# A change to a kernel

A Trainium2 kernel in raw Bass. Each change is traced through the code before it is run; then its result is given, and at the end why.

## The inputs

From the reference program:

~~~python
kernel_name = 'mk_prb_d1_jaxref_r4_4aa810'
~~~

The reference program's inputs, by name, type and shape:

~~~text
L0_attn_hidden_states: float32 [4, 1024, 512]
L0_attn_Wq: float32 [512, 2048]
L0_attn_bq: float32 [2048]
L0_attn_Wcmp: float32 [512, 1]
L0_attn_bcmp: float32 [1]
L0_attn_Wk: float32 [512, 128]
L0_attn_bk: float32 [128]
L0_attn_Wv: float32 [512, 128]
L0_attn_bv: float32 [128]
L0_attn_Wlk: float32 [512, 2048]
L0_attn_blk: float32 [2048]
L0_attn_Wlv: float32 [512, 2048]
L0_attn_blv: float32 [2048]
L0_attn_qn_w: float32 [128]
L0_attn_kn_w: float32 [128]
L0_attn_Wo: float32 [2048, 512]
L0_attn_bo: float32 [512]
L0_ffn_input2: float32 [512, 512]
L0_ffn_scale: float32 []
L0_ffn_scale1: float32 []
~~~

## The kernel

This version passes the check below. Parts that the changes do not touch are left out, as marked.

~~~python
from contextlib import ExitStack
import concourse.bass as bass
from concourse import mybir
F32 = mybir.dt.float32
F32R = mybir.dt.float32r
BF16 = mybir.dt.bfloat16
F8 = mybir.dt.float8e4
ALU = mybir.AluOpType
ACT = mybir.ActivationFunctionType
NB, SEQ, HID, NH, D = 4, 1024, 512, 16, 128
NT = SEQ // 128
KT = HID // 128
# ... lines 13 to 18 stand in the diff
RMS_EPS = 128 * 1e-6
SQD = float(D) ** 0.5
XR, QR = 4, 2
C_ID, C_MK, C_MG, C_SEL, C_M32, C_N = 0, 128, 512, 640, 672, 704
AHEAD = 9
FIRST_TILES = 7
FIRST, LAST = -AHEAD, NU + 6
SIGNALS = (
# ... lines 27 to 33 stand in the diff
    "d_a0 d_a1 d_a2 d_a3 d_a4 d_a5 d_a6 d_a7 d_o0 d_o1 d_o2 d_o3 d_o4 d_o5 d_o6 d_o7"
).split()
def units_of(u):
    return [u] if u % 8 == 0 else [u - 1, u] if u % 2 == 0 else [u, u - 1]
def width(u):
    return 32 * (u % 8 + 1)
def nloc(u):
    return 128 if u % 8 == 0 else 256
# ... lines 42 to 47 left out
def tile_base(t):
    return t - AHEAD if t < 8 else 14 + 6 * (t - 8) if t < 16 else 64 * (t // 8 - 1) + 9 + 7 * (t % 8)
LAGS = {"stats": (0, 0, 0), "power": (0, 0, 0), "norm": (1, 1, 1), "turn": (2, 2, 3), "hi": (2, 2, 3), "lo": (2, 2, 3),
        "max": (2, 2, 3), "ew": (3, 3, 4), "wm": (3, 3, 4), "et": (3, 4, 8), "park": (3, 3, 4)}
BLOCK_LAGS = {"kv": (4, 5, 7), "put": (4, 5, 7), "rope": (5, 5, 7), "turn": (6, 7, 9), "hi": (6, 7, 9), "lo": (6, 7, 9)}
def tile_at(s, stage):
    for t in range(NTT):
        early = 2 if stage == "et" and t >= 8 and t % 8 == 7 else 0
        if tile_base(t) + LAGS[stage][min(t // 4, 2)] - early == s:
            return t
    return None
def block_at(s, stage):
    for k in range(NTT // 4):
        late = 2 if k >= 2 and k % 2 == 0 else 0
        if tile_base(4 * k + 3) + BLOCK_LAGS[stage][min(k, 2)] + late == s:
# ... lines 63 to 70 stand in the diff
def ffn_at(s, lag):
    for t in range(NTT):
        if ffn_base(t) + lag == s:
            return t
    return None
def weight_chunks():
# ... lines 77 to 84 left out
CHUNKS = weight_chunks()
# ... lines 86 to 93 left out
def build(nc, x, Wq, bq, Wcmp, bcmp, Wk, bk, Wv, bv, Wlk, blk, Wlv, blv, qnw, knw, Wo, bo,
# ... lines 95 to 100 left out
    with ctx:
        S = {name: ctx.enter_context(nc.semaphore("s_" + name)) for name in SIGNALS}
        xh = sb("xh", [128, NT, KT, 128], F32R)
        xl = sb("xl", [128, NT, KT, 128], F32R)
        xsh = sb("xsh", [128, KT, 128], F32R)
        xsl = sb("xsl", [128, KT, 128], F32R)
        ini = sb("ini", [128, 2, 512])
        wr = sb("wr", [128, 2, 512])
        wh = sb("wh", [128, 2, KT, 768], F32R)
        wl = sb("wl", [128, 2, KT, 768], F32R)
        woh = sb("woh", [128, 2, 512], F32R)
        wol = sb("wol", [128, 2, 512], F32R)
        acc = sb("acc", [128, NT, 512])
# ... lines 114 to 119 left out
        tA = sb("tA", [128, 2, NT, 64])
        tB = sb("tB", [128, 2, NT, 64])
        cA = sb("cA", [128, 2, 64])
        cB = sb("cB", [128, 2, 64])
        wqk = sb("wqk", [128, 64])
        P = sb("P", [128, 2, 2, 512])
# ... lines 126 to 140 left out
        a8 = sb("a8", [128, 4, 512], F8)
        b8 = sb("b8", [128, 4, 512], F8)
# ... lines 143 to 145 left out
        w2q = sb("w2q", [128, KT, 512], BF16)
        et = sb("et", [128, KT, 128])
        wkv = sb("wkv", [128, KT, 256])
# ... lines 149 to 151 left out
        wcb = sb("wcb", [128, 512])
        bob = sb("bob", [128, 512])
        br = sb("br", [128, 2, 2, 2, 128])
        cst = sb("cst", [128, C_N])
        minus1 = sb("minus1", [128, 128])
        junk = sb("junk", [128, 128], BF16)
# ... lines 158 to 165 stand in the diff
        eg = sb("eg", [128, 2, 128])
        wm = sb("wm", [128, 32])
        sm = sb("sm", [128, 16])
        smt = sb("smt", [128, 2, 12])
        st = sb("st", [128, 2, 12])
        mh = sb("mh", [128, 4])
# ... lines 172 to 179 left out
        isc = sb("isc", [128, 5])
        bcm = sb("bcm", [128, 1])
        wrow = P[:, 1, 0, 0:256]
# ... lines 183 to 185 left out
        bS2 = ctx.enter_context(nc.psum_tensor("bS", [128, 2, 512], F32))
# ... lines 187 to 195 left out
            return ap.bitcast(F32)
        def rows(t):
            return acc[:, t, :] if t < 8 else ini[:, t % 2, :]
        def rows_loaded(e, t):
            if t < 8:
                e.wait_ge(S["d_a%d" % t], 16)
# ... lines 202 to 208 stand in the diff
            p = 2 - u % 2
            return w[:, :, 0:p + 1:p, :]
        def logits_of(t):
            return (bY if t >= FIRST_TILES else bS[1])[:, 0:128]
        def out_of(u):
            return bQK if u == NU - 1 else bY
# ... lines 215 to 230 left out
        def weights_there(e, gi, parts):
            if gi < NG:
                e.wait_ge(S["split"], w_index(gi, parts[-1]) + 1)
            else:
                e.wait_ge(S["d_%s%d" % ("q" if parts[0] == 0 else "v", gi % 2)], 32 * len(parts) * (gi // 2 - 3))
        def wo_there(e, gi):
            if gi < NG:
                e.wait_ge(S["wolo"], o_index(gi, 1) + 1)
            else:
                e.wait_ge(S["d_h"], 64 * (gi - NG + 1))
        def run_sync(e):
            def load_chunk(q):
                kind, gi, c, _ = CHUNKS[q]
# ... lines 244 to 251 left out
                if kind == "o":
# ... lines 253 to 267 left out
            def keep_wo(gi, c):
                e.wait_ge(S["wolo"], o_index(gi, c) + 1)
                e.dma_start(kepto[gi, c, 0], f32(woh[:, c, :])).then_inc(S["d_ko"], 16)
                e.dma_start(kepto[gi, c, 1], f32(wol[:, c, :])).then_inc(S["d_ko"], 16)
            def fetch_w(gi, c):
# ... lines 273 to 277 left out
                landed = S["d_%s%d" % ("q" if c < 4 else "v", gi % 2)]
                for n, half in enumerate(w_halves(gi, c)):
                    e.dma_start(f32(half), kept_of(gi % NG, c, n)).then_inc(landed, 16)
            def fetch_wo(gi):
                e.wait_ge(S["wo"], 8 * gi)
                e.wait_ge(S["d_ko"], 16 * 4 * NG)
                for c in range(2):
                    e.dma_start(f32(woh[:, c, :]), kepto[gi % NG, c, 0]).then_inc(S["d_h"], 16)
                    e.dma_start(f32(wol[:, c, :]), kepto[gi % NG, c, 1]).then_inc(S["d_h"], 16)
            def load_bias(gi):
                g = gi % NG
                if gi >= 2:
                    e.wait_ge(S["raw"], 8 * (gi - 1))
                for j, w in enumerate((bq, blk)):
                    for h in range(2):
                        o = g * 256 + h * 128
                        src = w[o:o + 128].rearrange("(a d) -> a d", a=1).broadcast_to([128, 128])
# ... lines 295 to 314 stand in the diff
                e.wait_ge(S["init"], ffn_pos(t) + 1)
                e.dma_start(inis[t], ini[:, t % 2, :]).then_inc(S["d_is"], 16)
            def park_x(t):
                e.wait_ge(S["lo_x"], t + 1)
                e.dma_start(xs[t, 0], pair(f32(xsh[:, :, :]))).then_inc(S["d_xs"], 16)
                e.dma_start(xs[t, 1], pair(f32(xsl[:, :, :]))).then_inc(S["d_xs"], 16)
            def fetch_x(t):
                u = t // 8 * 64 - 8 + t % 8
                e.wait_ge(S["qk"], u + 1)
                e.wait_ge(S["v"], u + 1)
                e.wait_ge(S["d_xs"], 32 * (t - 7))
                e.dma_start(pair(f32(xh[:, t % 8])), xs[t, 0]).then_inc(S["d_r%d" % (t % 8)], 16)
                e.dma_start(pair(f32(xl[:, t % 8])), xs[t, 1]).then_inc(S["d_r%d" % (t % 8)], 16)
            def store(u):
# ... lines 329 to 337 stand in the diff
                for n, w in enumerate((a8, b8)):
# ... lines 339 to 359 stand in the diff
            load_acc(2)
            load_chunk(0)
            load_chunk(1)
            load_acc(3)
            load_acc(4)
            e.dma_start(wkv[:, :, 0:128], Wk.rearrange("(k p) n -> p k n", p=128)).then_inc(S["d_kv"], 16)
            e.dma_start(wkv[:, :, 128:256], Wv.rearrange("(k p) n -> p k n", p=128)).then_inc(S["d_kv"], 16)
            e.dma_start(bkv[:, 0:128], bk.rearrange("(a n) -> a n", a=1)).then_inc(S["d_kv"], 16)
            e.dma_start(bkv[:, 128:256], bv.rearrange("(a n) -> a n", a=1)).then_inc(S["d_kv"], 16)
# ... lines 369 to 373 left out
            e.dma_start(wrow[:, 0:128], bc(qnw, 128)).then_inc(S["d_t"], 16)
            e.dma_start(wrow[:, 128:256], bc(knw, 128)).then_inc(S["d_t"], 16)
            e.dma_start(tA[:, 1], tabs[0]).then_inc(S["d_t"], 16)
            e.dma_start(tB[:, 1], tabs[1]).then_inc(S["d_t"], 16)
            e.dma_start(cA[:, :, :], ctabs[0]).then_inc(S["d_t"], 16)
            e.dma_start(cB[:, :, :], ctabs[1]).then_inc(S["d_t"], 16)
            load_chunk(4)
            load_chunk(5)
            load_bias(0)
            e.dma_start(bob[:, :], bc(bo, 512)).then_inc(S["d_3"], 16)
            e.dma_start(blT[:, :], blv.rearrange("(h d) -> d h", d=128),
                        allow_slow_non_contiguous=True).then_inc(S["d_3"], 16)
            qnext = 6
# ... lines 387 to 394 stand in the diff
                    park_x(tile_at(s, "park"))
                if u6 is not None and (u6 // 8) % 8 == 7 and s < NU:
                    store(u6)
                if u8 is not None and (u8 // 8) % 8 == 7 and u8 + 8 < NU:
                    load_acc(u8 // 64 * 8 + 8 + u8 % 8)
                if u2 is not None and (u2 // 8) % 8 == 7 and u2 + 8 < NU:
# ... lines 401 to 404 left out
                for kind, gi, c, split_at in CHUNKS:
                    if kind == "w" and max(split_at, 0) + 2 == s:
                        keep(gi, c)
                    if kind == "o" and split_at + 2 == s:
                        keep_wo(gi, c)
                if s >= 56 and s % 8 < 6 and s // 8 + 1 < NU // 8:
                    fetch_w(s // 8 + 1, s % 8)
                if s % 8 == 6 and 0 < s // 8 + 1 < NU // 8:
                    load_bias(s // 8 + 1)
# ... lines 414 to 426 stand in the diff
                    load_ini(t)
            for u in range(NU - 7, NU):
# ... lines 429 to 435 stand in the diff
                if u < 8:
                    e.wait_ge(S["lo_x"], u + 1)
                elif u // 8 % NG == 0:
                    e.wait_ge(S["d_r%d" % (u % 8)], 32 * (u // 64))
            def proj_qk(u, half):
# ... lines 441 to 447 left out
                for kt in (0, 1) if half == 0 else (2, 3):
                    a, al = xh[:, i, kt, :], xl[:, i, kt, :]
                    b, bl = wh[:, w, kt, 0:512], wl[:, w, kt, 0:512]
                    e.matmul(bQK[:, :], a, b, start=kt == 0, stop=False)
                    e.matmul(bQK[:, :], a, bl, start=False, stop=False)
                    last = e.matmul(bQK[:, :], al, b, start=False, stop=kt == 3)
                if half == 1:
                    last.then_inc(S["qk"], 1)
            def proj_v(u):
# ... lines 457 to 462 left out
                for kt in range(KT):
                    a, al = xh[:, i, kt, :], xl[:, i, kt, :]
                    b, bl = wh[:, w, kt, 512:768], wl[:, w, kt, 512:768]
                    e.matmul(bVC[:, 0:256], a, b, start=kt == 0, stop=False)
                    e.matmul(bVC[:, 0:256], a, bl, start=False, stop=False)
                    last = e.matmul(bVC[:, 0:256], al, b, start=False, stop=kt == KT - 1)
# ... lines 469 to 477 left out
            def scores(u, h):
                b, i, C = u // 64, u % 8, width(u)
                if h == 0:
                    e.wait_ge(S["lo_qk"], u + 1)
                    if u == 0:
                        e.wait_ge(S["eg"], FIRST_TILES)
                    if b == 0 and i % 4 == 0:
                        e.wait_ge(S["lo_ck"], i // 4 + 1)
# ... lines 486 to 496 left out
            def turn_p(u):
                nb = u % 8 // 4 + 1
                for h in range(2):
# ... lines 500 to 509 left out
                    for n in range(nb):
# ... lines 511 to 535 left out
            def out_proj(u, h):
# ... lines 537 to 549 left out
                if h == 1:
                    last.then_inc(S["wo"], 1)
                    free["Y"] = ("acc", u + 1)
            def turn_x(t):
                e.wait_ge(S["xn"], t + 1)
                if free["T"]:
                    e.wait_ge(S[free["T"][0]], free["T"][1])
                for kt in range(KT):
                    last = e.transpose(bT[:, kt * 128:(kt + 1) * 128], xt[:, t % XR, kt * 128:(kt + 1) * 128], ident)
                last.then_inc(S["xt"], 1)
                free["T"] = ("lo_x", t + 1)
            def logits(t):
                e.wait_ge(S["dg"], t + 1)
                if t >= FIRST_TILES:
                    e.wait_ge(S[free["Y"][0]], free["Y"][1])
                    free["Y"] = ("eg", t + 1)
                elif t:
                    e.wait_ge(S["eg"], t)
                e.matmul(logits_of(t), minus1[:, :], dg[:, :], start=True, stop=True).then_inc(S["bc"], 1)
            def entries(t):
                e.wait_ge(S["wm"], t + 1)
# ... lines 571 to 573 left out
                for kt in range(KT):
                    last = e.matmul(entries_of(t)[:, kt * 32:(kt + 1) * 32], xt[:, t % XR, kt * 128:(kt + 1) * 128], wm[:, :],
                                    start=True, stop=True)
                last.then_inc(S["et"], 1)
                free[bank] = ("put_et", t + 1)
            def entries_ffn(t, f):
                e.wait_ge(S["wm"], t + 1)
                e.wait_ge(S[free["T"][0]], free["T"][1])
                e.wait_ge(S["q8"], 4 + ffn_pos(f) + 1)
                e.wait_ge(S[free["Y"][0]], free["Y"][1])
                for kt in range(KT):
                    c = slice(kt * 128, (kt + 1) * 128)
                    m = e.matmul(entries_of(t)[:, kt * 32:(kt + 1) * 32], xt[:, t % XR, c], wm[:, :], start=True, stop=True)
                    if kt == KT - 1:
                        m.then_inc(S["et"], 1)
                    last = e.matmul(bY[:, :], q8[:, ffn_pos(f) % QR, c], w2q[:, kt, :], start=kt == 0, stop=kt == KT - 1)
                last.then_inc(S["ff"], 1)
                free["T"] = ("put_et", t + 1)
                free["Y"] = ("init", ffn_pos(f) + 1)
            def ckv(k):
                e.wait_ge(S["put_et"], 4 * k + 4)
                e.wait_ge(S[free["Y"][0]], free["Y"][1])
                if k == 0:
                    e.wait_ge(S["d_kv"], 16 * 4)
                    e.wait_ge(S["nb"], 1)
                for kt in range(KT):
                    e.matmul(bY[:, 0:256], et[:, kt, :], wkv[:, kt, :], start=kt == 0, stop=False)
                e.matmul(bY[:, 0:256], minus1[0:1, :], bkv[:, :], start=False, stop=True).then_inc(S["kv"], 1)
                free["Y"] = ("lo_cv", k + 1)
            def turn_ck(k):
                e.wait_ge(S["cks"], k + 1)
                e.wait_ge(S[free["T"][0]], free["T"][1])
                e.transpose(bT[:, 0:128], ckr[:, 0:128], ident).then_inc(S["ct"], 1)
                free["T"] = ("lo_ck", k + 1)
            def ffn(t):
                e.wait_ge(S["q8"], 4 + ffn_pos(t) + 1)
                e.wait_ge(S[free["Y"][0]], free["Y"][1])
                for kt in range(KT):
                    last = e.matmul(bY[:, :], q8[:, ffn_pos(t) % QR, kt * 128:(kt + 1) * 128], w2q[:, kt, :],
                                    start=kt == 0, stop=kt == KT - 1)
                last.then_inc(S["ff"], 1)
                free["Y"] = ("init", ffn_pos(t) + 1)
            e.wait_ge(S["d_c"], 16)
            for s in range(FIRST, 0):
# ... lines 618 to 620 left out
                if tile_at(s, "et") is not None:
                    entries(tile_at(s, "et"))
                if block_at(s, "kv") is not None:
                    ckv(block_at(s, "kv"))
            for s in range(NU):
# ... lines 626 to 628 left out
                if block_at(s, "turn") is not None:
                    turn_ck(block_at(s, "turn"))
# ... lines 631 to 635 left out
                if block_at(s, "kv") is not None:
                    ckv(block_at(s, "kv"))
                if tile_at(s, "et") is not None and ffn_at(s, 3) is not None:
                    entries_ffn(tile_at(s, "et"), ffn_at(s, 3))
                elif tile_at(s, "et") is not None:
                    entries(tile_at(s, "et"))
                elif ffn_at(s, 3) is not None:
                    ffn(ffn_at(s, 3))
# ... lines 644 to 687 left out
        def run_scalar(e):
# ... lines 689 to 701 left out
            def hi_p(u):
                nb = u % 8 // 4 + 1
# ... lines 704 to 706 left out
                e.activation(flat(pch[:, 0:nb]), bP[1][:, 0:nb * 256], ACT.Copy).then_inc(S["hi_p"], 1)
# ... lines 708 to 744 left out
            def hi_c(u):
# ... lines 746 to 748 left out
                if u == 0:
                    e.wait_ge(S["bl"], 1)
# ... lines 751 to 754 left out
            def hi_wo(q):
                gi, c = CHUNKS[q][1:3]
                e.wait_ge(S["d_w%d" % (q % 2)], 16 * LANDED[q])
                if gi >= 1:
                    e.wait_ge(S["wo"], 8 * gi)
                    e.wait_ge(S["d_ko"], 64 * gi)
                e.activation(woh[:, c, :], wr[:, q % 2, :], ACT.Copy).then_inc(S["wohi"], 1)
            def hi_x(t):
                e.wait_ge(S["xt"], t + 1)
                if t >= 9:
                    e.wait_ge(S["d_xs"], 32 * (t - 8))
# ... lines 766 to 775 stand in the diff
                e.activation(b8[:, slot8(t), :], bT[:, :], ACT.Copy, scale=isc[:, 2:3],
                             saturate=False).then_inc(S["b8"], 1)
            def cast_w2(kt):
                e.wait_ge(S["d_u%d" % (kt % 3)], 16 * (kt // 3 + 1))
# ... lines 780 to 786 stand in the diff
                e.wait_ge(S["wl"], t + 1)
                if t == 0:
                    e.wait_ge(S["d_c"], 16)
                if t >= 1:
                    e.wait_ge(S["bc"], t)
                e.activation(dg[:, :], ident, ACT.Copy, scale=smt[:, t % 2, 2:3]).then_inc(S["dg"], 1)
            def exp_w(t):
                e.wait_ge(S["eg"], t + 1)
                if t >= 2:
                    e.wait_ge(S["wm"], t - 1)
                e.activation(eg[:, t % 2, :], eg[:, t % 2, :], ACT.Exp, scale=-1.0, bias=smt[:, t % 2, 3:4], accum_out=smt[:, t % 2, 4:5])
                e.activation(smt[:, t % 2, 5:6], smt[:, t % 2, 2:3], ACT.Exp, bias=smt[:, t % 2, 3:4]).then_inc(S["ew"], 1)
            def put_et(t):
                e.wait_ge(S["et"], t + 1)
                if t >= 4:
                    e.wait_ge(S["kv"], t // 4)
                e.activation(et[:, :, (t % 4) * 32:(t % 4 + 1) * 32], entries_of(t).rearrange("p (k c) -> p k c", k=KT),
# ... lines 804 to 815 left out
            def hi_ck(k):
# ... lines 817 to 820 left out
                c = slice((k % 2) * 128, (k % 2 + 1) * 128)
                if b == 0:
                    dst = qkh[:, :, 3 + k % 2, :]
                    src = bT[:, 0:128].unsqueeze(1).broadcast_to([128, 2, 128])
# ... lines 825 to 827 left out
            e.dma_start(wcb[:, :], Wcmp.rearrange("n a -> a n").broadcast_to([128, 512])).then_inc(S["d_g"], 16)
            e.dma_start(bcm[:, :], bc(bcmp, 1)).then_inc(S["d_g"], 16)
            e.dma_start(isc[:, 0:1], bc(sc0, 1)).then_inc(S["d_s"], 16)
            e.dma_start(isc[:, 1:2], bc(sc1, 1)).then_inc(S["d_s"], 16)
            e.wait_ge(S["ones"], 1)
            e.activation(junk[:, 0:1], mh[:, 0:1], ACT.Exp)
            for s in range(FIRST, 0):
                if tile_at(s, "ew") is not None:
                    exp_w(tile_at(s, "ew"))
                if tile_at(s, "hi") is not None:
                    hi_x(tile_at(s, "hi"))
                    cast_x(tile_at(s, "hi"))
                if tile_at(s, "norm") is not None:
                    diagonal(tile_at(s, "norm"))
                if tile_at(s, "et") is not None:
                    put_et(tile_at(s, "et"))
                if block_at(s, "put") is not None:
                    put_kv(block_at(s, "put"))
            for s in range(NU):
# ... lines 847 to 849 left out
                if block_at(s, "hi") is not None:
                    hi_ck(block_at(s, "hi"))
                if tile_at(s, "hi") is not None:
                    hi_x(tile_at(s, "hi"))
                    cast_x(tile_at(s, "hi"))
                if block_at(s, "put") is not None:
                    put_kv(block_at(s, "put"))
                if tile_at(s, "et") is not None:
                    put_et(tile_at(s, "et"))
# ... lines 859 to 884 left out
                if s in W2_STEPS:
                    cast_w2(W2_STEPS.index(s))
# ... lines 887 to 911 left out
        def run_vector(e):
# ... lines 913 to 935 left out
            def neg_r(u):
                e.wait_ge(S["r4"], u + 1)
                e.tensor_scalar(ngr[:, u % 4], r4[:, u % 4, 0:4:2], -1.0, None, ALU.mult,
                                ALU.bypass).then_inc(S["ngr"], 1)
            def mask_cmp(u):
                d_ = bS2[:, :, 256 + width(u) - 32:256 + width(u)]
                e.wait_ge(S["s"], 2 * u + 2)
                e.tensor_tensor(d_, d_, cst[:, C_M32:C_M32 + 32].unsqueeze(1).broadcast_to([128, 2, 32]),
# ... lines 944 to 953 left out
            def neg_max(u):
# ... lines 955 to 960 left out
                else:
                    e.wait_ge(S["r4"], u + 1)
                    by, first, r = -1.0, ALU.mult, r4[:, u % 4, 0:4:2]
                e.scalar_tensor_tensor(out=nm[:, u % 4], in0=m, scalar=by, in1=r.unsqueeze(2).broadcast_to([128, 2, 2]),
                                       op0=first, op1=ALU.mult).then_inc(S["nm"], 1)
# ... lines 966 to 977 left out
            def sums(u):
                e.wait_ge(S["s8"], u + 1)
                e.wait_ge(S["el"], 2 * u + 2)
                e.tensor_scalar(rs[:, u % 4], su[:, u % 4], 1e-9, None, ALU.max, ALU.bypass).then_inc(S["rs0"], 1)
            def inverse(u):
                e.wait_ge(S["s8"], u + 1)
                e.wait_ge(S["el"], 2 * u + 2)
                if u % 8 == 0:
                    e.wait_ge(S["rs0"], u // 8 + 1)
# ... lines 987 to 994 left out
            def add_out(u):
                a = acc[:, u % 8, :]
                e.wait_ge(S["wo"], u + 1)
                if (u // 8) % 8 != 0:
                    e.wait_ge(S["acc"], u - 7)
                elif u < 64:
                    e.wait_ge(S["xn"], u + 1)
                else:
                    e.wait_ge(S["bo"], u // 64 * 8 + u % 8 - 7)
                e.tensor_tensor(a, out_of(u)[:, :], a, ALU.add).then_inc(S["acc"], 1)
# ... lines 1005 to 1008 left out
            def norm_stats(t):
                rows_loaded(e, t)
                if t >= 2:
                    e.wait_ge(S["xn"], t - 1)
                e.bn_stats(st[:, t % 2, 0:6], rows(t)).then_inc(S["bs"], 1)
                e.wait_ge(S["bs"], t + 1)
                e.bn_aggr(st[:, t % 2, 6:8], st[:, t % 2, 0:6]).then_inc(S["ba"], 1)
                e.wait_ge(S["ba"], t + 1)
                e.tensor_scalar(st[:, t % 2, 8:9], st[:, t % 2, 7:8], 1e-5, None, ALU.add, ALU.bypass).then_inc(S["xv"], 1)
            def normalise(t):
                xs = xt[:, t % XR, :]
# ... lines 1020 to 1026 stand in the diff
                if t >= 2:
                    e.wait_ge(S["ew"], t - 1)
                e.tensor_tensor_reduce(junkd[:, :], xs, wcb[:, :], 1.0, bcm[:, 0:1], ALU.mult, ALU.add,
                                       smt[:, t % 2, 2:3]).then_inc(S["wl"], 1)
            def lo_x(t):
                hi, lo = (xh[:, t], xl[:, t]) if t < 8 else (xsh[:, :, :], xsl[:, :, :])
                e.wait_ge(S["b8"], t + 1)
                if t >= 9:
                    e.wait_ge(S["d_xs"], 32 * (t - 8))
                e.tensor_tensor(pair(lo), bT[:, :], f32(pair(hi)), ALU.subtract).then_inc(S["lo_x"], 1)
            def group_max(t):
                e.wait_ge(S["bc"], t + 1)
                if t >= 2:
                    e.wait_ge(S["ew"], t - 1)
                e.tensor_tensor_reduce(eg[:, t % 2, :], logits_of(t), cst[:, C_MG:C_MG + 128], 1.0, -GONE, ALU.add, ALU.min,
                                       smt[:, t % 2, 3:4]).then_inc(S["eg"], 1)
            def excess(n):
                if n < KT:
                    e.wait_ge(S["c8"], n + 1)
# ... lines 1046 to 1056 stand in the diff
                e.tensor_scalar(qb[:, :], b, 120.0, -120.0, ALU.min, ALU.max).then_inc(S["qb"], 1)
                e.wait_ge(S["qb"], n + 1)
                e.tensor_tensor(qb[:, :], b, qb[:, :], ALU.subtract).then_inc(S["qd"], 1)
            def rejoin(n):
                dst = w2q[:, n, :] if n < KT else q8[:, (n - KT) % QR, :]
                e.wait_ge(S["qd"], n + 1)
                if n >= KT + QR:
                    e.wait_ge(S["ff"], n - KT - QR + 1)
                e.scalar_tensor_tensor(out=dst, in0=qb[:, :], scalar=2.0, in1=qa[:, :], op0=ALU.mult,
                                       op1=ALU.add).then_inc(S["qs"], 1)
            def weights4(t):
                e.wait_ge(S["ew"], t + 1)
                e.reciprocal(smt[:, t % 2, 10:11], smt[:, t % 2, 4:5]).then_inc(S["re"], 1)
                e.wait_ge(S["re"], t + 1)
                if t >= 1:
                    e.wait_ge(S["et"], t)
                e.tensor_scalar(wm[:, :], cst[:, C_SEL:C_SEL + 32], smt[:, t % 2, 10:11], smt[:, t % 2, 5:6], ALU.mult,
                                ALU.mult).then_inc(S["wm"], 1)
# ... lines 1075 to 1081 stand in the diff
                e.scalar_tensor_tensor(out=a, in0=bY[:, :], scalar=isc[:, 4:5], in1=a, op0=ALU.mult,
                                       op1=ALU.add).then_inc(S["init"], 1)
            def lo_p(u):
                n = (u % 8 // 4 + 1) * 256
                e.wait_ge(S["hi_p"], u + 1)
                nb = u % 8 // 4 + 1
                e.tensor_tensor(flat(pcl[:, 0:nb]), bP[1][:, 0:n], f32(flat(pch[:, 0:nb])),
                                ALU.subtract).then_inc(S["lo_p"], 1)
            def lo_cv(k):
                b = k // 2
                e.wait_ge(S["css"], k + 1)
                e.tensor_tensor(cvl[:, b % 2, k % 2, :], bY[:, 128:256], f32(cvh[:, b % 2, k % 2, :]),
                                ALU.subtract).then_inc(S["lo_cv"], 1)
            def rope_ck(k):
# ... lines 1096 to 1102 stand in the diff
                e.tensor_tensor(ckr[:, 64:128], ckr[:, 64:128], wqk[:, :], ALU.mult).then_inc(S["crest"], 1)
                e.wait_ge(S["cm"], k + 1)
                e.tensor_tensor(ckr[:, 0:64], ct[:, 0, :], ct[:, 1, :], ALU.add).then_inc(S["cadd"], 1)
                e.wait_ge(S["ckp"], k + 1)
                e.wait_ge(S["cadd"], k + 1)
                e.wait_ge(S["crest"], k + 1)
                e.tensor_scalar(ckr[:, 0:128], ckr[:, 0:128], sm[:, 14:15], None, ALU.mult,
                                ALU.bypass).then_inc(S["cks"], 1)
            def lo_ck(k):
                e.wait_ge(S["hi_ck"], k + 1)
                if k < 2:
                    lo, hi = qkl[:, :, 3 + k, :], qkh[:, :, 3 + k, :]
                    src = bT[:, 0:128].unsqueeze(1).broadcast_to([128, 2, 128])
                else:
                    c = slice((k % 2) * 128, (k % 2 + 1) * 128)
                    lo, hi, src = ckl[:, c], ckh[:, c], bT[:, 0:128]
                e.tensor_tensor(lo, src, f32(hi), ALU.subtract).then_inc(S["lo_ck"], 1)
            for s in range(FIRST, 0):
                if tile_at(s, "stats") is not None:
                    norm_stats(tile_at(s, "stats"))
                if s == FIRST + 1:
                    e.wait_ge(S["d_s"], 16 * 2)
                    e.tensor_scalar(isc[:, 2:4], isc[:, 0:2], 0.5, None, ALU.mult, ALU.bypass)
                    e.reciprocal(sm[:, 14:16], isc[:, 0:2]).then_inc(S["rsc"], 1)
                    e.wait_ge(S["rsc"], 1)
                    e.tensor_tensor(isc[:, 4:5], sm[:, 14:15], sm[:, 15:16], ALU.mult).then_inc(S["isc"], 1)
                if s == FIRST + 1:
                    e.wait_ge(S["d_g"], 16 * 2)
                if s == FIRST + 2:
                    e.wait_ge(S["d_c"], 16)
# ... lines 1133 to 1138 stand in the diff
                    normalise(tile_at(s, "norm"))
                if tile_at(s, "max") is not None:
                    group_max(tile_at(s, "max"))
# ... lines 1142 to 1149 stand in the diff
                    lo_ck(block_at(s, "lo"))
                if u2 is not None:
                    mask_max(u2, 0)
                    mask_cmp(u2)
                    max8(u2, 0)
                    mask_max(u2, 1)
# ... lines 1156 to 1162 left out
                if ffn_at(s, 3) is not None:
                    init(ffn_at(s, 3))
                if block_at(s, "put") is not None:
                    lo_cv(block_at(s, "put"))
# ... lines 1167 to 1194 left out
                if tile_at(s, "wm") is not None:
                    weights4(tile_at(s, "wm"))
                if block_at(s, "rope") is not None:
                    rope_ck(block_at(s, "rope"))
# ... lines 1199 to 1204 left out
                if ffn_at(s, 0) is not None:
                    excess(KT + ffn_pos(ffn_at(s, 0)))
                if ffn_at(s, 1) is not None:
                    rejoin(KT + ffn_pos(ffn_at(s, 1)))
                if s - 1 in W2_STEPS:
                    excess(W2_STEPS.index(s - 1))
                    rejoin(W2_STEPS.index(s - 1))
                if s == 0:
                    e.wait_ge(S["d_3"], 32)
                    e.tensor_scalar(blT[:, :], blT[:, :], 0.5, None, ALU.mult, ALU.bypass).then_inc(S["bl"], 1)
# ... lines 1215 to 1242 left out
        def run_gpsimd(e):
# ... lines 1244 to 1253 left out
            def power_ck(k):
                e.wait_ge(S["cke"], k + 1)
                e.tensor_tensor(sm[:, 14:15], sm[:, 13:14], mh[:, 0:1], ALU.pow).then_inc(S["ckp"], 1)
            def rope_rest(u):
                kr = raw[:, u % 2, :, 1, 64:128]
                e.wait_ge(S["sq"], u + 1)
                e.tensor_tensor(kr, kr, wqk[:, :].unsqueeze(1).broadcast_to([128, 2, 64]),
                                ALU.mult).then_inc(S["krest"], 1)
# ... lines 1262 to 1268 left out
            def normalise_p(u, h):
# ... lines 1270 to 1276 left out
                    e.wait_ge(S["rs"], u + 1)
                    e.wait_ge(S["sub"], u + 1)
                e.tensor_scalar(pl, pl, rs[:, u % 4, h, 1:2], 0.5, ALU.mult, ALU.mult)
                e.tensor_scalar(pc, pc, rs[:, u % 4, h, 0:1], 0.5, ALU.mult, ALU.mult).then_inc(S["norm"], 1)
            def rope_b(u):
                e.wait_ge(S["raw"], u + 1)
# ... lines 1283 to 1289 stand in the diff
                                           tB[:, :, u % 8, d_].unsqueeze(1).broadcast_to([128, 2, 2, 32]), ALU.mult)
                last.then_inc(S["t2"], 1)
                e.tensor_tensor(t1[:, :, :, :], raw[:, u % 2, :, :, 0:64],
                                tA[:, :, u % 8, :].unsqueeze(1).broadcast_to([128, 2, 2, 64]), ALU.mult).then_inc(S["t1"], 1)
            def split(q):
                _, gi, c, _ = CHUNKS[q]
# ... lines 1296 to 1302 left out
                e.tensor_scalar(h_, src, 1.0, 1.0, ALU.mult, ALU.mult).then_inc(S["sh"], 1)
                e.wait_ge(S["sh"], w_index(gi, c) + 1)
                e.tensor_tensor(l_, src, f32(h_), ALU.subtract).then_inc(S["split"], 1)
            def add_bo(t):
                a = acc[:, t % 8, :]
                if t < 8:
                    e.wait_ge(S["acc"], 56 + t + 1)
                    e.wait_ge(S["d_3"], 32)
                else:
                    e.wait_ge(S["d_a%d" % (t % 8)], 16 * (t // 8 + 1))
                e.tensor_tensor(a, a, bob[:, :], ALU.add).then_inc(S["bo0" if t < 8 else "bo"], 1)
            def quant_nan(n):
                dst = w2q[:, n, :] if n < KT else q8[:, (n - KT) % QR, :]
# ... lines 1316 to 1318 left out
                e.tensor_scalar(qn[:, :], dst, BIG / 450.0, 0.0, ALU.mult, ALU.mult).then_inc(S["qn"], 1)
                e.wait_ge(S["qn"], n + 1)
                e.tensor_tensor(dst, dst, qn[:, :], ALU.add).then_inc(S["q8"], 1)
            def new_ck(b, n):
                e.wait_ge(S["lo_ck"], 2 * b + n + 1)
                e.wait_ge(S["s"], 2 * (64 * b - 1) + 2)
                for dst, src in ((qkh, ckh), (qkl, ckl)):
# ... lines 1326 to 1351 stand in the diff
            e.wait_ge(S["ones"], 1)
            for s in range(FIRST, LAST):
                u0, u2 = unit_at(s, 0), unit_at(s, 2)
                if u2 is not None and u2 % 64 == 63 and u2 + 1 < NU:
                    new_ck(u2 // 64 + 1, 0)
                if u0 is not None:
# ... lines 1358 to 1361 left out
                if ffn_at(s, 2) is not None:
                    quant_nan(KT + ffn_pos(ffn_at(s, 2)))
                if s - 2 in W2_STEPS:
                    quant_nan(W2_STEPS.index(s - 2))
                if block_at(s, "rope") is not None:
                    power_ck(block_at(s, "rope"))
                if s < 0 and tile_at(s, "power") is not None:
                    power_x(tile_at(s, "power"))
                if s < 0:
# ... lines 1371 to 1376 stand in the diff
                    power_qk(u0)
                if u2 is not None:
                    keep_8(u2)
                    normalise_p(u2, 0)
                    normalise_p(u2, 1)
                if s >= 0 and tile_at(s, "power") is not None:
# ... lines 1383 to 1389 left out
                if s >= 64 and s // 64 < NB and 3 <= s % 64 < 11:
# ... lines 1391 to 1428 left out
def kernel(**inputs):
# ... lines 1430 to 1438 left out
    for name, v in given.items():
# ... lines 1440 to 1442 left out
        args.append(nc.dram_tensor("in_" + name, a.shape, mybir.dt.from_np(a.dtype), kind="ExternalInput").ap())
    out = nc.dram_tensor("out_0", (NB, SEQ, HID), F32, kind="ExternalOutput").ap()
# ... lines 1445 to 1447 left out
~~~

## The check

Each version is built for the chip and then run in the instruction-level simulator with its race detector on. The run must end, and the outputs must be finite and agree with the reference within bounds. A version can fail by a data race, a semaphore race, a deadlock, NaN or inf, wrong values, a read of memory that it has not written, or a refusal by the build. The simulator fills memory that was never written with NaN and refuses most reads of bytes that still belong to an earlier tile.

## Change 1, to the kernel above

~~~diff
--- before.py
+++ after.py
@@ -13,6 +13,7 @@
 NG = NH // 2
 NU = NB * NG * NT
 NTT = NB * NT
+NL = 16
 NEG = -1e30
 GONE = -3e38
 BIG = 3.4e38
@@ -27,7 +28,7 @@
     "tr qk v s ptl ptc c wo xt bc et kv ct ff "
     "kscale hi_qk pl hi_p lo_p lo_cv sq el es put_v hi_c wohi hi_x b8 ew put_et css hi_ck c8 "
     "lo_qk rs raw t1 krest add ngr mc m8 ttr mr nm lo_c acc wolo bs ba xv xn wl dg lo_x "
-    "eg re wm init nb cke cm crest cadd cks lo_ck bl rsc isc wk tab rs0 "
+    "eg re wm init nb cke cm crest cadd cks lo_ck bl rsc isc wk tab ctab rs0 "
     "r4 rstd ckp norm t2 sh split bo bo0 ones newck e8 s8 sub sqs qb qd qs qn q8 "
     "d_c d_s d_g d_3 d_t d_kv d_w0 d_w1 d_k0 d_k1 d_ko d_q0 d_q1 d_v0 d_v1 d_h d_f d_e0 d_e1 d_e2 d_e3 d_80 d_81 d_82 d_b0 d_b1 d_xs d_i0 d_i1 d_is d_u0 d_u1 d_u2 "
     "d_r0 d_r1 d_r2 d_r3 d_r4 d_r5 d_r6 d_r7 "
@@ -63,8 +64,8 @@
             return k
     return None
 def ffn_base(t):
-    return 64 * (NB - 1) + 6 + 7 * t if t < 8 else tile_base(t) + 5
-W2_STEPS = (5, 8, 10, 13)
+    return 64 * (NB - 1) + 2 + 7 * t // 2 if t < NL else tile_base(t) + 5
+W2_STEPS = (66, 68, 70, 72)
 FFN_ORDER = sorted(range(NTT), key=ffn_base)
 def ffn_pos(t):
     return FFN_ORDER.index(t)
@@ -158,8 +159,8 @@
         xs = nc.dram_tensor("xs", (NTT, 2, 128, 512), F32, kind="Internal").ap()
         kept = nc.dram_tensor("kept", (NG, 6, 2, 128, 512), F32, kind="Internal").ap()
         kepto = nc.dram_tensor("kepto", (NG, 2, 2, 128, 512), F32, kind="Internal").ap()
-        part = nc.dram_tensor("part", (NT, 128, 512), F32, kind="Internal").ap()
-        eights = nc.dram_tensor("eights", (NT, 2, 128, 512), F8, kind="Internal").ap()
+        part = nc.dram_tensor("part", (NL, 128, 512), F32, kind="Internal").ap()
+        eights = nc.dram_tensor("eights", (NL, 2, 128, 512), F8, kind="Internal").ap()
         inis = nc.dram_tensor("inis", (NTT, 128, 512), F32, kind="Internal").ap()
         junkd = sb("junkd", [128, 512], BF16)
         dg = sb("dg", [128, 128])
@@ -202,7 +203,7 @@
             else:
                 e.wait_ge(S["d_i%d" % (t % 2)], 16 * ((t - 8) // 2 + 1))
         def slot8(t):
-            return t % 4 if t < 8 else 3
+            return t % 4 if t < NL else 3
         def bc(ap, n):
             return ap.rearrange("(a n) -> a n", a=1).broadcast_to([128, n])
         def qk_of(w, u):
@@ -295,20 +296,23 @@
                         e.dma_start(br[:, gi % 2, h, j, :], src).then_inc(S["d_b%d" % (gi % 2)], 16)
             def load_acc(t):
                 i = t % 8
-                if t < 8:
-                    e.dma_start(acc[:, i, :], x[0, i * 128:(i + 1) * 128, :]).then_inc(S["d_a%d" % i], 16)
+                if t >= 8:
+                    e.wait_ge(S["d_o%d" % i], 16 * (t // 8))
+                if t < NL:
+                    e.dma_start(acc[:, i, :], x[t // 8, i * 128:(i + 1) * 128, :]).then_inc(S["d_a%d" % i], 16)
                     return
-                e.wait_ge(S["d_is"], 16 * (t - 7))
-                e.wait_ge(S["d_o%d" % i], 16 * (t // 8))
+                e.wait_ge(S["d_is"], 16 * (t - NL + 1))
                 e.dma_start(acc[:, i, :], inis[t]).then_inc(S["d_a%d" % i], 16)
             def load_w2(kt):
-                e.wait_ge(S["et"], kt % 3 + 6)
+                e.wait_ge(S["et"], kt % 3 + NL - 2)
                 if kt >= 3:
                     e.wait_ge(S["c8"], kt - 2)
                 e.dma_start(xt[:, kt % 3 + 1, :], W2[kt * 128:(kt + 1) * 128, :]).then_inc(S["d_u%d" % (kt % 3)], 16)
             def load_ini(t):
-                if t >= 10:
-                    e.wait_ge(S["d_is"], 16 * (t - 9))
+                if 10 <= t < NL + 2:
+                    e.wait_ge(S["xn"], t - 1)
+                if t >= NL + 2:
+                    e.wait_ge(S["d_is"], 16 * (t - NL - 1))
                 e.dma_start(ini[:, t % 2, :], x[t // 8, (t % 8) * 128:(t % 8 + 1) * 128, :]).then_inc(
                     S["d_i%d" % (t % 2)], 16)
             def park_ini(t):
@@ -329,9 +333,11 @@
                 b, i = u // 64, u % 8
                 if b == 0:
                     e.wait_ge(S["bo0"], i + 1)
-                    e.dma_start(part[i], acc[:, i, :]).then_inc(S["d_o%d" % i], 16)
+                else:
+                    e.wait_ge(S["acc"], u + 1)
+                if b < NL // 8:
+                    e.dma_start(part[8 * b + i], acc[:, i, :]).then_inc(S["d_o%d" % i], 16)
                     return
-                e.wait_ge(S["acc"], u + 1)
                 e.dma_start(out[b, i * 128:(i + 1) * 128, :], acc[:, i, :]).then_inc(S["d_o%d" % i], 16)
             def park_eights(t):
                 e.wait_ge(S["b8"], t + 1)
@@ -339,21 +345,21 @@
                     e.dma_start(eights[t, n], w[:, t % 4, :]).then_inc(S["d_e%d" % (t % 4)], 16)
             def fetch_eights(t):
                 if t < 3:
-                    e.wait_ge(S["d_e%d" % t], 64)
+                    e.wait_ge(S["d_e%d" % t], 8 * NL)
                 else:
                     e.wait_ge(S["qd"], KT + ffn_pos(t - 3) + 1)
                 for n, w in enumerate((a8, b8)):
                     e.dma_start(w[:, t % 3, :], eights[t, n]).then_inc(S["d_8%d" % (t % 3)], 16)
             def fetch_part(t):
-                e.wait_ge(S["d_o%d" % t], 16)
+                e.wait_ge(S["d_o%d" % (t % 8)], 16 * (t // 8 + 1))
                 if t < 2:
-                    e.wait_ge(S["d_is"], 16 * (NTT - 8))
+                    e.wait_ge(S["d_is"], 16 * (NTT - NL - 1 + t))
                 else:
                     e.wait_ge(S["d_f"], 16 * (t - 1))
                 e.dma_start(ini[:, t % 2, :], part[t]).then_inc(S["d_i%d" % (t % 2)], 16)
             def store_whole(t):
                 e.wait_ge(S["init"], ffn_pos(t) + 1)
-                e.dma_start(out[0, t * 128:(t + 1) * 128, :], ini[:, t % 2, :]).then_inc(S["d_f"], 16)
+                e.dma_start(out[t // 8, t % 8 * 128:(t % 8 + 1) * 128, :], ini[:, t % 2, :]).then_inc(S["d_f"], 16)
             load_acc(0)
             load_acc(1)
             e.dma_start(cst[:, :], consts).then_inc(S["d_c"], 16)
@@ -387,8 +393,8 @@
             for s in range(FIRST, LAST):
                 u6, u2 = unit_at(s, 7), unit_at(s, 2)
                 u8 = unit_at(s, 9)
-                if tile_at(s, "hi") is not None and tile_at(s, "hi") < 8:
-                    park_eights(tile_at(s, "hi"))
+                if tile_at(s - 1, "hi") is not None and tile_at(s - 1, "hi") < NL:
+                    park_eights(tile_at(s - 1, "hi"))
                 if 64 <= s < NU and s % 8 == 5:
                     fetch_wo(s // 8)
                 if tile_at(s, "park") is not None and tile_at(s, "park") >= 8:
@@ -414,13 +420,13 @@
                 if s + 2 in W2_STEPS:
                     load_w2(W2_STEPS.index(s + 2))
                 t = ffn_at(s, 5)
-                if t is not None and t >= 8:
+                if t is not None and t >= NL:
                     park_ini(t)
-                if t is not None and t < 8:
+                if t is not None and t < NL:
                     store_whole(t)
-                if ffn_at(s, -2) is not None and ffn_at(s, -2) < 8:
+                if ffn_at(s, -2) is not None and ffn_at(s, -2) < NL:
                     fetch_eights(ffn_at(s, -2))
-                if ffn_at(s, 1) is not None and ffn_at(s, 1) < 8:
+                if ffn_at(s, 1) is not None and ffn_at(s, 1) < NL:
                     fetch_part(ffn_at(s, 1))
                 t = tile_at(s + 1, "stats")
                 if t is not None and t >= 8:
@@ -429,7 +435,7 @@
                 store(u)
             for i in range(NT):
                 e.wait_ge(S["d_o%d" % i], 16 * NB)
-            e.wait_ge(S["d_f"], 16 * NT)
+            e.wait_ge(S["d_f"], 16 * NL)
         def run_tensor(e):
             free = {"T": None, "Y": None, "V": None}
             def x_there(u):
@@ -766,10 +772,10 @@
                 dst = xh[:, t] if t < 8 else xsh[:, :, :]
                 e.activation(pair(dst), bT[:, :], ACT.Copy).then_inc(S["hi_x"], 1)
             def cast_x(t):
-                if 4 <= t < 8:
-                    e.wait_ge(S["d_e%d" % (t % 4)], 32)
-                if t >= 8:
-                    e.wait_ge(S["qd"], KT + (ffn_pos(t - 1) + 1 if t > 8 else 0))
+                if 4 <= t < NL:
+                    e.wait_ge(S["d_e%d" % (t % 4)], 32 * (t // 4))
+                if t >= NL:
+                    e.wait_ge(S["qd"], KT + (ffn_pos(t - 1) + 1 if t > NL else 0))
                 if t == 0:
                     e.wait_ge(S["isc"], 1)
                 e.activation(a8[:, slot8(t), :], bT[:, :], ACT.Copy, scale=isc[:, 0:1], saturate=False)
@@ -780,7 +786,7 @@
                 if kt:
                     e.wait_ge(S["qd"], kt)
                 else:
-                    e.wait_ge(S["d_e3"], 64)
+                    e.wait_ge(S["d_e3"], 8 * NL)
                 e.activation(a8[:, 3, :], xt[:, kt % 3 + 1, :], ACT.Copy, scale=isc[:, 1:2], saturate=False)
                 e.activation(b8[:, 3, :], xt[:, kt % 3 + 1, :], ACT.Copy, scale=isc[:, 3:4], saturate=False).then_inc(S["c8"], 1)
             def diagonal(t):
@@ -1020,7 +1026,7 @@
                 e.wait_ge(S["rstd"], t + 1)
                 if t >= XR:
                     e.wait_ge(S["et"], t - XR + 1)
-                if 9 <= t < 12:
+                if NL + 1 <= t < NL + 4:
                     e.wait_ge(S["c8"], KT)
                 e.tensor_scalar(xs, rows(t), st[:, t % 2, 6:7], st[:, t % 2, 9:10], ALU.subtract, ALU.mult).then_inc(S["xn"], 1)
                 e.wait_ge(S["xn"], t + 1)
@@ -1046,11 +1052,11 @@
                     a, b = a8[:, 3, :], b8[:, 3, :]
                 else:
                     t = FFN_ORDER[n - KT]
-                    if t < 8:
+                    if t < NL:
                         e.wait_ge(S["d_8%d" % (t % 3)], 32 * (t // 3 + 1))
                     else:
                         e.wait_ge(S["b8"], t + 1)
-                    a, b = a8[:, t % 3 if t < 8 else 3, :], b8[:, t % 3 if t < 8 else 3, :]
+                    a, b = a8[:, t % 3 if t < NL else 3, :], b8[:, t % 3 if t < NL else 3, :]
                 if n:
                     e.wait_ge(S["qs"], n)
                 e.tensor_scalar(qa[:, :], a, 240.0, -240.0, ALU.min, ALU.max)
@@ -1075,7 +1081,7 @@
             def init(t):
                 a = ini[:, t % 2, :]
                 e.wait_ge(S["ff"], ffn_pos(t) + 1)
-                if t < 8:
+                if t < NL:
                     e.wait_ge(S["d_i%d" % (t % 2)], 16 * (t // 2 + NTT // 2 - 3))
                 else:
                     e.wait_ge(S["xn"], t + 1)
@@ -1096,7 +1102,7 @@
                 e.wait_ge(S["css"], k + 1)
                 e.tensor_scalar(sm[:, 13:14], sm[:, 12:13], RMS_EPS, None, ALU.add, ALU.bypass).then_inc(S["cke"], 1)
                 if k == 0:
-                    e.wait_ge(S["tab"], 1)
+                    e.wait_ge(S["ctab"], 1)
                 e.tensor_tensor(ct[:, 0, :], ckr[:, 0:64], cA[:, k % 2, :], ALU.mult)
                 e.tensor_tensor(ct[:, 1, 0:32], ckr[:, 32:64], cB[:, k % 2, 0:32], ALU.mult)
                 e.tensor_tensor(ct[:, 1, 32:64], ckr[:, 0:32], cB[:, k % 2, 32:64], ALU.mult).then_inc(S["cm"], 1)
@@ -1133,6 +1139,8 @@
                 if s == FIRST + 4:
                     e.wait_ge(S["d_kv"], 16 * 4)
                     e.tensor_scalar(bkv[:, :], bkv[:, :], -1.0, None, ALU.mult, ALU.bypass).then_inc(S["nb"], 1)
+                if block_at(s, "rope") is not None:
+                    rope_ck(block_at(s, "rope"))
                 if tile_at(s, "wm") is not None:
                     weights4(tile_at(s, "wm"))
                 if tile_at(s, "norm") is not None:
@@ -1142,8 +1150,6 @@
                     lo_x(tile_at(s, "lo"))
                 if block_at(s, "put") is not None:
                     lo_cv(block_at(s, "put"))
-                if block_at(s, "rope") is not None:
-                    rope_ck(block_at(s, "rope"))
             for s in range(NU):
                 u0, u1, u2, u3, u4, u5 = (unit_at(s, lag) for lag in range(6))
                 if block_at(s, "lo") is not None:
@@ -1283,7 +1289,7 @@
                 if u >= 1:
                     e.wait_ge(S["add"], u)
                 else:
-                    e.wait_ge(S["tab"], 1)
+                    e.wait_ge(S["tab"], 4)
                 for k in range(2):
                     d_, s_ = slice(32 * k, 32 * k + 32), slice(32 - 32 * k, 64 - 32 * k)
                     last = e.tensor_tensor(t2[:, :, :, d_], raw[:, u % 2, :, :, s_],
@@ -1326,26 +1332,28 @@
                     s_ = f32(src[:, n * 128:(n + 1) * 128]).unsqueeze(1).broadcast_to([128, 2, 128])
                     last = e.tensor_copy(dst[:, :, 3 + n, :], s_)
                 last.then_inc(S["newck"], 1)
+            def tables_ck():
+                e.wait_ge(S["d_t"], 16 * 6)
+                w = wrow[:, 128:256]
+                e.tensor_scalar(w, w, SQD, 1.0, ALU.mult, ALU.mult).then_inc(S["wk"], 1)
+                e.wait_ge(S["wk"], 1)
+                e.tensor_tensor(cA[:, :, :], cA[:, :, :], w[:, 0:64].unsqueeze(1).broadcast_to([128, 2, 64]), ALU.mult)
+                for k in range(2):
+                    d_, s_ = slice(32 * k, 32 * k + 32), slice(32 - 32 * k, 64 - 32 * k)
+                    e.tensor_tensor(cB[:, :, d_], cB[:, :, d_], w[:, s_].unsqueeze(1).broadcast_to([128, 2, 32]),
+                                    ALU.mult)
+                e.tensor_tensor(wqk[:, :], wrow[:, 64:128], wrow[:, 192:256], ALU.mult).then_inc(S["ctab"], 1)
             def tables():
                 b8_ = [128, NT, 64]
-                e.wait_ge(S["d_t"], 16 * 6)
                 for j in range(2):
                     w = wrow[:, j * 128:(j + 1) * 128]
                     if j:
-                        e.tensor_scalar(w, w, SQD, 1.0, ALU.mult, ALU.mult).then_inc(S["wk"], 1)
                         e.wait_ge(S["wk"], 1)
                     e.tensor_tensor(tA[:, j], tA[:, 1], w[:, 0:64].unsqueeze(1).broadcast_to(b8_), ALU.mult)
                     for k in range(2):
                         d_, s_ = slice(32 * k, 32 * k + 32), slice(32 - 32 * k, 64 - 32 * k)
                         e.tensor_tensor(tB[:, j, :, d_], tB[:, 1, :, d_],
-                                        w[:, s_].unsqueeze(1).broadcast_to([128, NT, 32]), ALU.mult)
-                w = wrow[:, 128:256]
-                e.tensor_tensor(cA[:, :, :], cA[:, :, :], w[:, 0:64].unsqueeze(1).broadcast_to([128, 2, 64]), ALU.mult)
-                for k in range(2):
-                    d_, s_ = slice(32 * k, 32 * k + 32), slice(32 - 32 * k, 64 - 32 * k)
-                    e.tensor_tensor(cB[:, :, d_], cB[:, :, d_], w[:, s_].unsqueeze(1).broadcast_to([128, 2, 32]),
-                                    ALU.mult)
-                e.tensor_tensor(wqk[:, :], wrow[:, 64:128], wrow[:, 192:256], ALU.mult).then_inc(S["tab"], 1)
+                                        w[:, s_].unsqueeze(1).broadcast_to([128, NT, 32]), ALU.mult).then_inc(S["tab"], 1)
             e.memset(minus1[:, :], -1.0)
             e.memset(sq[:, :, 128:129], RMS_EPS)
             e.memset(mh[:, :], -0.5).then_inc(S["ones"], 1)
@@ -1371,6 +1379,8 @@
                     for q, c in enumerate(CHUNKS):
                         if c[0] == "w" and c[3] == s:
                             split(q)
+                if s == -3:
+                    tables_ck()
                 if s == -2:
                     tables()
                 if u0 is not None:
~~~

### Trace

1. Hunks in diff order:
 - `NL = 16`; new signal `ctab`.
 - `ffn_base`: late tiles are t < 16, at `194 + 7*t//2`. `W2_STEPS` becomes 66, 68, 70, 72.
 - `part` and `eights` grow to 16 entries; `slot8` splits at NL.
 - `load_acc`, `load_w2`, `load_ini`: new waits (d_o, et, xn, d_is).
 - `store`, `fetch_eights`, `fetch_part`, `store_whole`: 16 late tiles (d_o, d_e, d_f, d_is).
 - Sync loop: `park_eights` one step later; final d_f wait.
 - `cast_x`, `cast_w2`, `normalise`, `excess`, `init`: thresholds move to NL.
 - Vector: `rope_ck` moves to before `weights4` and waits on `ctab`.
 - `rope_b` waits `tab` 4; `tables_ck` splits off from `tables` and runs at s == -3.

2. Schedule. NU = 4*8*8 = 256 and LAST = 262. Tiles 16..23 have tile_base 73..122 and tiles 24..31 have 137..186, so their FFN bases are 78..127 and 142..191. Late tiles take 194, 197, 201, ..., 246. FFN_ORDER is therefore 16..31, then 0..15, and ffn_pos(0) = 16. The last ffn is at 249, below NU, and the last `store_whole` is at 251. Bases are distinct, so `ffn_at` drops none.

3. a8/b8 slots. Can `cast_x` overwrite eights not yet parked? Each park adds 32 to `d_e[t%4]`. `cast_x(8)` waits 64, which is tiles 0 and 4; `cast_x(12)` waits 96. Park of tile 15 is at s = 59+1 = 60, and then d_e3 is 128 = `8 * NL`, which `cast_w2(0)` awaits at 66 before writing slot 3. Parking a step later cannot starve `cast_x`, which needs the park of tile t-4: tile 0 parks at s = -6, tile 4 casts at -3. `cast_x(16)` waits qd 4, so all four W2 chunks have left slot 3, and `cast_x(17)` waits qd for tile 16. Closed.

4. Late eights. `fetch_eights(0..2)` waits 128 on d_e0..d_e2, covering every parked tile of those remainders on the same sync queue. For tile 3, 7, 11 or 15, d_e3 is covered through the qd wait: it follows `excess`, hence c8, hence `cast_w2(0)`'s d_e3 wait. Tile t >= 3 reuses slot t%3 after qd of t-3; `d_8` of `32*(t//3+1)` matches two DMAs each. The DRAM index 15 fits.

5. xt for W2. Loads are issued at s = 64, 66, 68, 70 into slots 1, 2, 3, 1. The last tiles there are 13, 14, 15, and the waits are et 14, 15, 16; the fourth also waits c8 1. The et of tile 15 falls at 56+8-2 = 62. Tile 16 uses slot 0; tiles 17, 18, 19 wait c8 4 through `NL + 1 <= t < NL + 4`. No write overlaps a reader. W2 quantisation ends at s = 74, and the first FFN excess is at 78.

6. ini. Do tiles 8..15, no longer parked there, lose their release? `load_ini(10)` waits xn 9, so tile 8's statistics and normalisation have finished on VectorE. `load_ini(17)` waits xn 16, covering tile 15. `load_ini(18)` waits d_is 16, the first park, tile 16, at s = 83 before the load at 86. `fetch_part(0)` at 195 waits 240: fifteen parks, through tile 30, slot 0's last occupant. Park 31 is issued at 196, so it cannot supply that count. `fetch_part(1)` at 198 waits 256. `init(0)` needs d_i0 = 16*13: twelve loads for tiles 8..30 plus one fetch. `init(15)` needs 20 on d_i1: twelve plus eight. Counts agree.

7. Can d_f mix two stores? `fetch_part(2)` at 202 waits 16 for store 0 (199), while store 1 is issued at 202 just before it. The Trainium skill's DMA page warns that shared-semaphore increments from DMAs in flight can fill a count together. The old spacing already had this: base gap 7 puts store t-1 at base(t)-2, before `fetch_part(t)` at base(t)+1, with the same threshold. In the new version store t-1 additionally waits init(t-1), issued three steps after store t-2, so the margin is narrower, but the structure the detector sees is unchanged. It remains a modest risk, as does d_is in `load_acc(22)` with park 23 outstanding.

8. acc for batch 1. `load_acc(8)` at s = 65 waits d_o0 16, the store issued at 63. It loads raw x; `add_bo(8)` at 67 waits d_a0 32. `store(120..127)` waits acc u+1 and writes part[8..15]. `load_acc(16)` waits d_o 32 and d_is 16. `fetch_part(8)` waits d_o0 32. `init` then adds FFN to x + bias + attention, and `store_whole` writes `out[1, ...]`. Values agree, and each d_o still gets four stores.

9. Cycle around s = 64..74? Sync reaches `load_w2(1)` at 66 after store(59), and `load_w2(3)` at 70 after store(63), which needs bo0 8. GpSimd's add_bo placement for those tiles is left out. The matching W2 excess on vector falls at 69 and 73, and quant_nan at 70 and 74, each later than the step where its store is issued. No printed cycle appears.

10. Tables. Six d_t DMAs give 96. `tables_ck` scales wrow's second half, waits wk, then writes cA, cB and wqk; `ctab` is on its last operation. `tables` does not rescale; j = 0 reads the unscaled tA[:,1], tB[:,1] before j = 1 rewrites them. `tab` now gets 2*2 = 4 increments, and rope_b's wait is 4. Each GpSimd core works on its own partitions, so no cross-core reading arises. wrow aliases P slot 1; the printed chain to its first reuse runs through rope_b, hence tab 4, though the exact P write is left out.

11. `rope_ck(0)` at s = -1. It waits css from put_kv at -2, ctab from -3, and ckp from `power_ck`, which precedes GpSimd's other work at -1. GpSimd's step -2 needs only vector statistics from earlier steps. Moving ahead of `weights4` makes vector wait earlier, but css relies on scalar and tensor work of -2, whose vector inputs were issued at -2 or before. No cycle. wqk is complete when ctab is.

12. PSUM. bY still passes through `free["Y"]`; late ffn calls start at 197, after the last et at 192 and kv at 193, so they take the plain `ffn` branch and wait for the previous owner. Init order follows FFN_ORDER on both engines.

13. Weighing: no certain fault emerges. The riskiest new access is reuse of ini for tiles 10..17, closed by `e.wait_ge(S["xn"], t - 1)`; the residual doubt is the shared d_f count and unseen lines. The forecast is a pass.

Verdict before the run: it passes the check (chance of passing: 83 in 100).

### Result

The version failed with a semaphore race.

~~~text
SemaphoreRace: SP (I-1414) waits for semaphore $209 s_d_f >= 16, which can be met by SP (I-1390) (incremented it to 16) and also by SP (I-1408) (incremented it to 32): on hardware the wait may pass after either.
~~~

## Trying a fix

The SP queue waits in I-1414 for `s_d_f` >= 16, and I-1390 (to 16) or I-1408 (to 32) can supply it. These are `fetch_part(2)`, `store_whole(0)` and `store_whole(1)`. The new `ffn_base` gives 194, 197 and 201, so store 1 and fetch 2 both fall at s = 202, with the store first. The old order issued fetch 1 (206) after store 0 (203) and before store 1 (210), which likely ordered the stores; now fetch 1 (198) precedes store 0 (199). Step 7 saw the overlap but judged the structure unchanged. Store t-1 must be issued after the wait for store t-2. Calling `fetch_part` before `store_whole` supplies this for every t; raising the count would also wait for a store in the other slot.

~~~diff
--- before.py
+++ after.py
@@ -420,4 +420,6 @@
                 if s + 2 in W2_STEPS:
                     load_w2(W2_STEPS.index(s + 2))
+                if ffn_at(s, 1) is not None and ffn_at(s, 1) < NL:
+                    fetch_part(ffn_at(s, 1))
                 t = ffn_at(s, 5)
                 if t is not None and t >= NL:
@@ -427,6 +429,4 @@
                 if ffn_at(s, -2) is not None and ffn_at(s, -2) < NL:
                     fetch_eights(ffn_at(s, -2))
-                if ffn_at(s, 1) is not None and ffn_at(s, 1) < NL:
-                    fetch_part(ffn_at(s, 1))
                 t = tile_at(s + 1, "stats")
                 if t is not None and t >= 8:
~~~

For even t the gap is 4, so fetch t now precedes store t-1 within one step; for odd t it is a step earlier. Each wait of `16 * (t - 1)` then counts exactly the stores issued, and the next follows it. Fetch t needs only store t-2, so no cycle arises. Parks end at 196, before the 256 wait at 198. The remaining risk is a hidden race, such as `d_is` at `load_acc(22)`, whose spacing is unchanged. Chance of passing: 80 in 100.

The patched version passed the check.

The run shows that the semaphore race is gone and that the check finds nothing behind it; the patched version was not run on a chip. The patch cures the fault. At even t, store t-1 now issues behind the fetch's wait. The cause's "must be issued after the wait for store t-2" is stricter than the rule: it would also do to order store t-1 after the increments of store t-2. The forecast's "Fetch t needs only store t-2" omits the fetch's `d_o` wait. The cause's account of the old order is likely, but untested. `load_acc(22)` still waits with park 23 outstanding.

## Why change 1 failed

A wait for a count tells which DMA finished only if each increment it did not count is ordered after the wait, or after the increments it counted. The message names one wait that either of two stores can meet, and the Trainium skill's DMA page gives the danger: two in-flight DMAs sharing a semaphore can fill a count together.

The passing kernel had the same count and the same order of store and wait, so the second condition had to protect it. Likely it did so through `init(1)`, which waits on `d_i1`. That count included a fetch issued on SP after store 0, and the skill's page says a completion increment lands only after every earlier write from that SDMA engine. In the failing version that fetch comes before store 0, and no printed wait replaces the link.

A chip's wait can therefore pass before store 0 is complete. Within one ring the refill's write still comes after the store's earlier read, so rows still being stored are at risk only where the two DMAs put them on different engines; that damage is not run.

The trace in hindsight. Step 7 reached the exact place and cited the right rule. It then excused the pair with "the structure the detector sees is unchanged". The count and the order of store and wait were unchanged, but the spacing was not, and with it moved the place of `fetch_part(1)` relative to store 0.

The test it needed starts with the one step 6 applied to park 31, which is to list every increment issued before the wait, and then asks whether anything had already ordered the later one after the first. For `d_f` in the new version nothing printed had.

Step 7 also says the new version's store "additionally waits init(t-1)"; `e.wait_ge(S["init"], ffn_pos(t) + 1)` stands in both versions. It spoke of all t, but in the new version only even t has store t-1 ahead of the fetch.

Its other doubt, `d_is` in `load_acc(22)`, remains unchanged in the patched version. That pass does not show it sound on a chip.

Step 11's "from earlier steps" is also inexact: `LAGS` gives `stats` and `power` the same lag, so tile 7 has both at -2. This plays no part in the failure, since vector's step -2 precedes its `rope_ck(0)` at -1.

To carry over. When a change moves DMAs that count on one semaphore, or the DMAs and waits between them, list for each wait every increment already issued. Each one that the wait does not count must be ordered after the increments that it does count; an earlier pass with another order or spacing does not show that.
